# A change to a kernel

A Trainium2 kernel in raw Bass. Each change is traced through the code before it is run; then its result is given, and at the end why.

## The inputs

From the reference program:

~~~python
kernel_name = 'mk_prb_d1_jaxref_r8_3b4b7d'
~~~

The reference program's inputs, by name, type and shape:

~~~text
L0_attn_x: float32 [16, 512, 128]
L0_attn_Wq: float32 [128, 128]
L0_attn_bq: float32 [128]
L0_attn_Wk: float32 [128, 128]
L0_attn_bk: float32 [128]
L0_attn_Wv: float32 [128, 128]
L0_attn_bv: float32 [128]
L0_attn_Wo: float32 [128, 128]
L0_attn_bo: float32 [128]
L0_ffn_gate_w: float32 [32, 128]
L0_ffn_gate_bias: float32 [32]
L0_ffn_expert_gate: float32 [32, 64, 128]
L0_ffn_expert_up: float32 [32, 64, 128]
L0_ffn_expert_down: float32 [32, 128, 64]
L0_ffn_shared_gate: float32 [128, 128]
L0_ffn_shared_up: float32 [128, 128]
L0_ffn_shared_down: float32 [128, 128]
~~~

## The kernel

This version passes the check below. Parts that the changes do not touch are left out, as marked.

~~~python
from contextlib import ExitStack
import numpy as np
import concourse.bass as bass
from concourse import mybir
F32 = mybir.dt.float32
F32R = mybir.dt.float32r
ALU = mybir.AluOpType
ACT = mybir.ActivationFunctionType
AX = mybir.AxisListType
P = 128
B, S, D = 16, 512, 128
TILES = S // P
HEADS, DH = 16, 8
PER, GROUPS = 4, 4
E, I = 32, 64
N_GROUP, TOP_K = 4, 8
PER_GROUP = E // N_GROUP
ROUTED_SCALING = 2.5
EPS = 1e-5
WARM = 40
PAIRS = E // 2
UNITS = PAIRS + 1
NEVER = -3e38
PREP_INPUTS, PREP_LOGITS, PREP_WEIGHTS = 5, 6, 16
FINISH = 3
C_IDENT = 0
C_NEG_W = C_IDENT + P
C_NEG_Q = C_NEG_W + 1
C_NEG_K = C_NEG_Q + 1
C_NEG_AUX = C_NEG_K + 1
C_RANK = C_NEG_AUX + 1
C_POW = C_RANK + TILES * N_GROUP
C_MASK_Q = C_POW + TILES
C_MASK_K = C_MASK_Q + P
C_AUX = C_MASK_K + P
C_END = C_AUX + S
def rows_of(x_rows, b):
    return x_rows[:, bass.ds((b + 1) * TILES, TILES), :]
def expert_phase(nc, t, dram):
    with ExitStack() as ctx:
        def sb(name, shape, dt=F32):
            return ctx.enter_context(nc.sbuf_tensor(name, shape, dt))
        def psum(name, shape):
            return ctx.enter_context(nc.psum_tensor(name, shape, F32))
        def sem(name):
            return ctx.enter_context(nc.semaphore(name))
        x_rows, xt_hi, xt_lo, const = t["x_rows"], t["xt_hi"], t["xt_lo"], t["const"]
        ident = const[:, C_IDENT:C_IDENT + P]
        WIDE = PAIRS * P
        later = x_rows[:, 4 * TILES:(B + 2) * TILES, :].rearrange("p n d -> p (n d)")
        wg_raw, wu_raw, wd_raw = [later[:, n * (WIDE + P):(n + 1) * (WIDE + P)] for n in range(3)]
        wg_hi, wg_lo = sb("wg_hi", [P, WIDE + P], F32R), sb("wg_lo", [P, WIDE + P], F32R)
        wu_hi, wu_lo = sb("wu_hi", [P, WIDE + P], F32R), sb("wu_lo", [P, WIDE + P], F32R)
        wd_hi, wd_lo = sb("wd_hi", [P, WIDE + P], F32R), sb("wd_lo", [P, WIDE + P], F32R)
        gate_w = sb("gate_w", [P, E])
        gate_b = sb("gate_b", [P, TILES, E])
# ... lines 57 to 67 left out
        TG = TILES * N_GROUP
# ... lines 69 to 94 left out
        up_ps = [psum(f"up_ps{n}", [P, S]) for n in range(2)]
        spread_ps = [psum(f"spread_ps{n}", [P, S]) for n in range(2)]
        ffn_ps = psum("ffn_ps", [P, S])
        prep_ps = psum("prep_ps", [P, S])
        x_in = [sem("x_in0"), sem("x_in1")]
        const_in = sem("const_in")
        small_in = sem("small_in")
        pick_in = sem("pick_in")
        wg_in, wu_in, wd_in = sem("wg_in"), sem("wu_in"), sem("wd_in")
        zeroed = sem("zeroed")
        w_rounded = sem("w_rounded")
        w_split = sem("w_split")
        picked = sem("picked")
        has_var, has_rstd, has_xn = sem("has_var"), sem("has_rstd"), sem("has_xn")
        has_xt = sem("has_xt")
        has_w_row = sem("has_w_row")
        has_wt_round = sem("has_wt_round")
        step = sem("step")
        prep_full, prep_free = sem("prep_full"), sem("prep_free")
        gate_full, gate_free = sem("gate_full"), sem("gate_free")
        up_full, up_free = sem("up_full"), sem("up_free")
        spread_full, spread_free = sem("spread_full"), sem("spread_free")
        ffn_free = sem("ffn_free")
        hi_full, hi_used = sem("hi_full"), sem("hi_used")
        lo_full, lo_used = sem("lo_full"), sem("lo_used")
        PREP_USES, PREP_EARLY = 4, 3
        block = ctx.enter_context(nc.Block())
        @block.sync
        def _(sp):
            sp.dma_start(rows_of(x_rows, 0), dram["x"][:, 0:TILES, :]).then_inc(x_in[0], 16)
            sp.dma_start(const[:, :], dram["const"]).then_inc(const_in, 16)
            sp.dma_start(gate_w[:, :], dram["gate_w"]).then_inc(small_in, 16)
            sp.dma_start(gate_b[:, :, :], dram["gate_b"]).then_inc(small_in, 16)
            sp.dma_start(bo[:, :], dram["bo"]).then_inc(small_in, 16)
            sp.dma_start(wg_raw, dram["wg"]).then_inc(wg_in, 16)
            sp.dma_start(wu_raw, dram["wu"]).then_inc(wu_in, 16)
            sp.dma_start(wd_raw, dram["wd"]).then_inc(wd_in, 16)
            sp.dma_start(rows_of(x_rows, 1), dram["x"][:, TILES:2 * TILES, :]).then_inc(x_in[1], 16)
            for n in range(4):
                sp.dma_start(pick_raw[n][0:2 * E, :], dram["pick"][:, n * S:(n + 1) * S]).then_inc(pick_in, 16)
            sp.wait_ge(w_split, 3)
            with sp.Fori(1, B // 2) as it:
                for half in range(2):
                    sp.wait_ge(x_in[half], it * 16)
                    b = it * 2 + half
                    sp.dma_start(rows_of(x_rows, b), dram["x"][:, bass.ds(b * TILES, TILES), :]).then_inc(x_in[half], 16)
            sp.wait_ge(x_in[0], B // 2 * 16)
            sp.dma_start(rows_of(x_rows, B), dram["x"][:, 0:TILES, :]).then_inc(x_in[0], 16)
        @block.gpsimd
        def _(pool):
            for d in range(3):
                pool.memset(beats[d][:, :, :], 0.0).then_inc(zeroed, 1)
            for n in range(2):
                pool.memset(weighted[n][:, :], 0.0).then_inc(zeroed, 1)
                pool.memset(w_hi[n][:, :].bitcast(F32), 0.0).then_inc(zeroed, 1)
                pool.memset(w_lo[n][:, :].bitcast(F32), 0.0).then_inc(zeroed, 1)
            pool.memset(x_rows[:, 0:TILES, :], 0.0).then_inc(zeroed, 1)
            pool.wait_ge(const_in, 16)
            def inverse_deviation(count):
                pool.wait_ge(has_var, count)
                pool.tensor_tensor(rstd[:, :], var_eps[:, :], const[:, C_POW:C_POW + TILES], ALU.pow).then_inc(has_rstd, 1)
            inverse_deviation(1)
            pool.wait_ge(w_rounded, 2)
            pool.tensor_tensor(wu_lo[:, :], wu_raw, wu_hi[:, :].bitcast(F32), ALU.subtract).then_inc(w_split, 1)
            pool.wait_ge(w_rounded, 3)
            pool.tensor_tensor(wd_lo[:, :], wd_raw, wd_hi[:, :].bitcast(F32), ALU.subtract).then_inc(w_split, 1)
            with pool.Fori(0, B // 2) as it:
                for half in range(2):
                    for u in range(UNITS):
                        k = half * UNITS + u
                        done = it * (2 * UNITS) + k
                        pool.wait_ge(hi_full, done + 3)
                        pool.wait_ge(lo_used, done + 2)
                        pool.tensor_tensor(w_lo[k % 2][:, :], weighted[k % 2][:, :], w_hi[k % 2][:, :].bitcast(F32), ALU.subtract).then_inc(lo_full, 1)
                        if u == 0:
                            inverse_deviation(it * 2 + half + 2)
        @block.scalar
        def _(act):
# ... lines 173 to 176 left out
            def copy_inputs(n, splits):
                if splits is not None:
                    act.wait_ge(has_xt, splits)
                act.wait_ge(prep_full, n)
                act.copy(xt_raw[:, :], prep_ps[:, :]).then_inc(prep_free, 1)
            def gate_tanh(n):
                act.wait_ge(prep_full, n)
                act.activation(th[:, :, :].rearrange("p t e -> p (t e)"), prep_ps[:, 0:TILES * E], ACT.Tanh, scale=0.5).then_inc(prep_free, 1)
            def round_weights(n):
                act.wait_ge(prep_full, n)
                act.copy(wt_round[:, :], prep_ps[0:2 * E, :]).then_inc(has_wt_round, 1)
            copy_inputs(1, None)
            gate_tanh(2)
            act.wait_ge(wg_in, 16)
            act.copy(wg_hi[:, :], wg_raw).then_inc(w_rounded, 1)
            act.wait_ge(wu_in, 16)
            act.copy(wu_hi[:, :], wu_raw).then_inc(w_rounded, 1)
            act.wait_ge(small_in, 48)
            act.wait_ge(pick_in, 64)
            for n in range(4):
                act.copy(pick[:, 4 * n:4 * n + 4, :].rearrange("p a b -> p (a b)"), pick_raw[n][0:2 * E, :]).then_inc(picked, 1)
            act.wait_ge(wd_in, 16)
            act.copy(wd_hi[:, :], wd_raw).then_inc(w_rounded, 1)
            round_weights(3)
            act.wait_ge(picked, 4)
            def round_weighted(done, b, u, slot):
                if u == 1:
                    act.wait_ge(up_free, done + 2)
                elif u == 0:
                    act.wait_ge(spread_free, b * PAIRS + 2)
                else:
                    act.wait_ge(spread_free, b * PAIRS + u + 1)
                act.wait_ge(hi_used, done + 1)
                act.wait_ge(lo_full, done + 1)
                act.copy(w_hi[slot][:, :], weighted[slot][:, :]).then_inc(hi_full, 1)
            def finish_ffn(b):
                act.wait_ge(lo_used, (b + 1) * UNITS + 3)
                act.wait_ge(prep_free, (b + 1) * PREP_USES + 1)
                act.activation(ffn_t[:, :], ffn_ps[:, :], ACT.Identity, bias=bo[:, 0:1]).then_inc(ffn_free, 1)
            with act.Fori(0, B // 2) as it:
                for half in range(2):
                    b = it * 2 + half
                    uses = b * PREP_USES + PREP_EARLY
                    for u in range(UNITS):
                        k = half * UNITS + u
                        done = it * (2 * UNITS) + k
                        if u == 2:
                            finish_ffn(b - 1)
                        act.wait_ge(gate_full, done + 1)
                        act.wait_ge(up_free, done + 1)
                        act.activation(silu[k % 2][:, :], gate_ps[k % 2][:, :], ACT.Silu).then_inc(gate_free, 1)
                        round_weighted(done, b, u, (k + 1) % 2)
                        if u == PREP_INPUTS:
                            copy_inputs(uses + 2, b + 1)
                        if u == PREP_LOGITS:
                            gate_tanh(uses + 3)
                        if u == PREP_WEIGHTS:
                            round_weights(uses + 4)
            round_weighted(B * UNITS, B, 0, (B * UNITS + 1) % 2)
            finish_ffn(B - 1)
        @block.vector
        def _(dve):
            V = nc.vector
# ... lines 240 to 243 left out
            def then(instruction):
                instruction.then_inc(step, 1)
                count[1] += 1
                dve.wait_ge(step, count[0] + count[1])
            def variance(b):
                rows = rows_of(x_rows, b)
                for i in range(TILES):
                    last = V.bn_stats(stats[:, i, :], rows[:, i, :])
                then(last)
                V.memset(spare[:, :], 0.0)
                for i in range(TILES):
                    last = V.bn_aggr(mean_var[:, i, :], stats[:, i, :])
                then(last)
                V.tensor_scalar(var_eps[:, :], mean_var[:, :, 1], EPS, None, ALU.add).then_inc(has_var, 1)
            def normalise(b, n):
                rows = rows_of(x_rows, b)
                dve.wait_ge(has_rstd, n)
                for i in range(TILES):
                    last = V.tensor_scalar(xn[:, i, :], rows[:, i, :], mean_var[:, i, 0:1], rstd[:, i:i + 1], ALU.subtract, ALU.mult)
                last.then_inc(has_xn, 1)
            def split_inputs(b, n):
                dve.wait_ge(prep_free, n)
                at = bass.ds(b * S, S)
                then(V.tensor_copy(xt_hi[:, at], xt_raw[:, :]))
                V.tensor_tensor(xt_lo[:, at], xt_raw[:, :], xt_hi[:, at].bitcast(F32), ALU.subtract).then_inc(has_xt, 1)
            def grp(a):
                return a[:, :, :].rearrange("p t (g e) -> p (t g) e", g=N_GROUP)
            def score_experts(n):
                dve.wait_ge(prep_free, n)
                then(V.tensor_scalar(scores[:, :, :], th[:, :, :], 0.5, 0.5, ALU.mult, ALU.add))
                then(V.tensor_tensor(choice[:, :, :], scores[:, :, :], gate_b[:, :, :], ALU.add))
            def pair_off():
                c = grp(choice)
                V.tensor_tensor(hi1[:, :, :], c[:, :, 0:4], c[:, :, 4:8], ALU.max)
                then(V.tensor_tensor(lo1[:, :, :], c[:, :, 0:4], c[:, :, 4:8], ALU.min))
                V.tensor_tensor(hi2[:, :, :], hi1[:, :, 0:2], hi1[:, :, 2:4], ALU.max)
                V.tensor_tensor(lo2a[:, :, :], hi1[:, :, 0:2], hi1[:, :, 2:4], ALU.min)
                then(V.tensor_tensor(lo2b[:, :, :], lo1[:, :, 0:2], lo1[:, :, 2:4], ALU.max))
                then(V.tensor_tensor(lo2[:, :, :], lo2a[:, :, :], lo2b[:, :, :], ALU.max))
            def group_scores():
                V.tensor_tensor(hi3[:, :], hi2[:, :, 0], hi2[:, :, 1], ALU.max)
                V.tensor_tensor(lo3a[:, :], hi2[:, :, 0], hi2[:, :, 1], ALU.min)
                then(V.tensor_tensor(lo3b[:, :], lo2[:, :, 0], lo2[:, :, 1], ALU.max))
                then(V.tensor_tensor(lo3[:, :], lo3a[:, :], lo3b[:, :], ALU.max))
                then(V.tensor_tensor(group_score[:, :, :].rearrange("p t g -> p (t g)"), hi3[:, :], lo3[:, :], ALU.add))
            def choose_groups():
                g = group_score
                for d in (1, 2, 3):
                    last = V.tensor_tensor(beats[d - 1][:, :, d:N_GROUP], g[:, :, 0:N_GROUP - d], g[:, :, d:N_GROUP], ALU.is_ge)
                then(last)
                for d in (1, 2, 3):
                    last = V.tensor_tensor(net[d - 1][:, :, :], beats[d - 1][:, :, d:N_GROUP + d], beats[d - 1][:, :, 0:N_GROUP], ALU.subtract)
                then(last)
                then(V.tensor_tensor(net[0][:, :, :], net[0][:, :, :], net[1][:, :, :], ALU.add))
                then(V.tensor_tensor(net[0][:, :, :], net[0][:, :, :], net[2][:, :, :], ALU.add))
            def mask_groups():
                rank = const[:, C_RANK:C_RANK + TG].rearrange("p (t g) -> p t g", t=TILES)
                then(V.tensor_tensor(group_on[:, :, :], net[0][:, :, :], rank, ALU.is_ge))
                on = group_on[:, :, :].rearrange("p t g -> p (t g)").unsqueeze(2).to_broadcast([P, TG, PER_GROUP])
                then(V.tensor_tensor(grp(masked), grp(choice), on, ALU.mult))
                then(V.tensor_scalar(masked[:, :, :], masked[:, :, :], 0.0, None, ALU.add))
            def choose_experts():
                for i in range(TILES):
                    last = V.max(top8[:, i, :], masked[:, i, :])
                then(last)
            def mark_experts():
                V.memset(spare[:, :], 0.0)
                for i in range(TILES):
                    last = V.match_replace(taken[:, i, :], top8[:, i, :], masked[:, i, :], NEVER)
                then(last)
                then(V.tensor_tensor(chosen[:, :, :], taken[:, :, :], masked[:, :, :], ALU.not_equal))
                then(V.tensor_tensor(chosen[:, :, :], chosen[:, :, :], scores[:, :, :], ALU.mult))
            def weigh_experts():
                then(V.tensor_reduce(w_sum[:, :], chosen[:, :, :], AX.X, ALU.add))
                then(V.tensor_scalar(w_sum[:, :], w_sum[:, :], 1e-20, None, ALU.add))
                then(V.reciprocal(w_sum[:, :], w_sum[:, :]))
                then(V.tensor_scalar(w_sum[:, :], w_sum[:, :], ROUTED_SCALING, None, ALU.mult))
                over = w_sum[:, :].unsqueeze(2).to_broadcast([P, TILES, E])
                for n in range(2):
                    last = V.tensor_tensor(w_row[:, :, n, :], chosen[:, :, :], over, ALU.mult)
                last.then_inc(has_w_row, 1)
            def split_weights(n):
                dve.wait_ge(has_wt_round, n)
                V.scalar_tensor_tensor(wt[:, :], wt_round[:, :].bitcast(F32), const[0:2 * E, C_NEG_W:C_NEG_W + 1],
                                       prep_ps[0:2 * E, :], ALU.mult, ALU.add).then_inc(prep_free, 1)
            def add_output(b):
                dve.wait_ge(prep_full, (b + 1) * PREP_USES + PREP_EARLY + 1)
                rows = rows_of(x_rows, b)
                V.tensor_tensor(rows, prep_ps[:, :].rearrange("p (t d) -> p t d", t=TILES), rows, ALU.add).then_inc(prep_free, 1)
            dve.wait_ge(const_in, 16)
            dve.wait_ge(zeroed, 10)
            dve.wait_ge(x_in[0], 16)
            variance(0)
# ... lines 337 to 342 left out
            steps_each = count[1]
            dve.wait_ge(w_rounded, 1)
            V.tensor_tensor(wg_lo[:, :], wg_raw, wg_hi[:, :].bitcast(F32), ALU.subtract).then_inc(w_split, 1)
            split_weights(1)
            with dve.Fori(0, B // 2) as it:
                for half in range(2):
# ... lines 349 to 351 left out
                    count[1] = 0
                    for u in range(UNITS):
                        k = half * UNITS + u
                        done = it * (2 * UNITS) + k
                        dve.wait_ge(up_full, done + 1)
                        dve.wait_ge(gate_free, done + 3)
                        if u == 0:
                            dve.wait_ge(lo_full, done + 2)
                            V.tensor_tensor(weighted[k % 2][:, :], up_ps[k % 2][:, :], silu[k % 2][:, :], ALU.mult).then_inc(up_free, 1)
                        else:
                            V.tensor_tensor(hidden[k % 2][:, :], up_ps[k % 2][:, :], silu[k % 2][:, :], ALU.mult).then_inc(up_free, 1)
                            pair = b * PAIRS + u - 1
                            dve.wait_ge(up_free, done + 3)
                            dve.wait_ge(spread_full, pair + 1)
                            dve.wait_ge(lo_full, done + 2)
                            V.tensor_tensor(weighted[k % 2][:, :], spread_ps[(u - 1) % 2][:, :], hidden[k % 2][:, :], ALU.mult).then_inc(spread_free, 1)
                        if u == FINISH:
# ... lines 369 to 396 left out
        def _(pe):
            def transpose_inputs(n, use):
                pe.wait_ge(has_xn, n)
                pe.wait_ge(prep_free, use + 1)
                for i in range(TILES):
                    last = pe.transpose(prep_ps[:, i * P:(i + 1) * P], xn[:, i, :], ident)
                last.then_inc(prep_full, 1)
            def route(use):
                pe.wait_ge(prep_free, use + 1)
                for i in range(TILES):
                    last = pe.matmul(prep_ps[:, i * E:(i + 1) * E], xt_raw[:, i * P:(i + 1) * P], gate_w[:, :], start=True, stop=True)
                last.then_inc(prep_full, 1)
            def transpose_weights(n, use):
                pe.wait_ge(has_w_row, n)
                pe.wait_ge(prep_free, use + 1)
                for i in range(TILES):
                    last = pe.matmul(prep_ps[0:2 * E, i * P:(i + 1) * P], w_row[:, i, :, :].rearrange("p a e -> p (a e)"), ident, start=True, stop=True)
                last.then_inc(prep_full, 1)
            def transpose_output(b):
                pe.wait_ge(ffn_free, b + 2)
                pe.wait_ge(prep_free, (b + 1) * PREP_USES + PREP_EARLY + 1)
                for i in range(TILES):
                    last = pe.transpose(prep_ps[:, i * P:(i + 1) * P], ffn_t[:, i * P:(i + 1) * P], ident)
                last.then_inc(prep_full, 1)
            def project(out, hi, lo, u, x_hi, x_lo):
                at = slice(u * P, (u + 1) * P)
                pe.matmul(out[:, :], hi[:, at], x_hi, start=True, stop=False)
                pe.matmul(out[:, :], hi[:, at], x_lo, start=False, stop=False)
                return pe.matmul(out[:, :], lo[:, at], x_hi, start=False, stop=True)
            def down_hi(done, b, u, slot):
                if u == 0:
                    pe.wait_ge(ffn_free, b + 1)
                pe.wait_ge(hi_full, done + 1)
                at = slice(u * P, (u + 1) * P)
                pe.matmul(ffn_ps[:, :], wd_hi[:, at], w_hi[slot][:, :], start=u == 0, stop=False)
                pe.matmul(ffn_ps[:, :], wd_lo[:, at], w_hi[slot][:, :], start=False, stop=False).then_inc(hi_used, 1)
            def down_lo(done, u, slot):
                pe.wait_ge(lo_full, done + 1)
                pe.matmul(ffn_ps[:, :], wd_hi[:, u * P:(u + 1) * P], w_lo[slot][:, :], start=False, stop=u == UNITS - 1).then_inc(lo_used, 1)
            pe.wait_ge(const_in, 16)
            transpose_inputs(1, 0)
            pe.wait_ge(small_in, 48)
            route(1)
            transpose_weights(1, 2)
            pe.wait_ge(w_split, 3)
            pe.wait_ge(picked, 4)
            pe.wait_ge(zeroed, 10)
            pe.matmul(ffn_ps[:, :], wd_hi[:, 0:P], w_hi[0][:, :], start=True, stop=False)
            with pe.Fori(0, B // 2) as it:
                for half in range(2):
                    b = it * 2 + half
                    uses = b * PREP_USES + PREP_EARLY
                    x_hi, x_lo = xt_hi[:, bass.ds(b * S, S)], xt_lo[:, bass.ds(b * S, S)]
                    pe.wait_ge(has_xt, b + 1)
                    for u in range(UNITS):
                        k = half * UNITS + u
                        done = it * (2 * UNITS) + k
                        down_lo(done, (u - 3) % UNITS, (k + 1) % 2)
                        pe.wait_ge(gate_free, done + 1)
                        project(gate_ps[k % 2], wg_hi, wg_lo, u, x_hi, x_lo).then_inc(gate_full, 1)
                        if u == FINISH:
                            transpose_output(b - 1)
                        pe.wait_ge(up_free, done + 1)
                        project(up_ps[k % 2], wu_hi, wu_lo, u, x_hi, x_lo).then_inc(up_full, 1)
                        if u:
                            pair = b * PAIRS + u - 1
                            if u == 1:
                                pe.wait_ge(prep_free, uses + 1)
                            pe.wait_ge(spread_free, pair + 1)
                            pe.matmul(spread_ps[(u - 1) % 2][:, :], pick[:, u - 1, :], wt[:, :], start=True, stop=True).then_inc(spread_full, 1)
                        down_hi(done, b, (u - 2) % UNITS, k % 2)
                        if u == PREP_INPUTS:
                            transpose_inputs(b + 2, uses + 1)
# ... lines 470 to 473 left out
            for n in range(3):
                down_lo(B * UNITS + n, UNITS - 3 + n, (n + 1) % 2)
                if n < 2:
                    down_hi(B * UNITS + n, B - 1, UNITS - 2 + n, n)
            transpose_output(B - 1)
def attention_phase(nc, t, dram):
    with ExitStack() as ctx:
        def sb(name, shape, dt=F32):
            return ctx.enter_context(nc.sbuf_tensor(name, shape, dt))
        def psum(name, shape):
            return ctx.enter_context(nc.psum_tensor(name, shape, F32))
        def sem(name):
            return ctx.enter_context(nc.semaphore(name))
        x_rows, xt_hi, xt_lo, const = t["x_rows"], t["xt_hi"], t["xt_lo"], t["const"]
        ident = const[:, C_IDENT:C_IDENT + P]
        GW = GROUPS * P
        weights = sb("weights", [P, 2 * PER, S])
        wq_raw, wk_raw, wv_raw = weights[:, 0, :], weights[:, 1, :], weights[:, 2, 0:D]
        aux_raw, aux_const = weights[0:3, 4:6, :], weights[0:3, 6:8, :]
        wq = [sb("wq_hi", [D, GW], F32R), sb("wq_lo", [D, GW], F32R)]
        wk = [sb("wk_hi", [D, GW], F32R), sb("wk_lo", [D, GW], F32R)]
        aux = sb("aux", [3, 2, GW], F32R)
        aux_rows = sb("aux_rows", [3, S], F32R)
        masks = sb("masks", [P, 2, P], F32R)
        ident_r = sb("ident_r", [P, P], F32R)
        wv = [sb("wv_hi", [D, D], F32R), sb("wv_lo", [D, D], F32R)]
        wo, bv = sb("wo", [D, D]), sb("bv", [P, D])
        x_seq = [sb("x_seq_hi", [D, S], F32R), sb("x_seq_lo", [D, S], F32R)]
        rounded = sb("rounded", [P, S], F32R)
        q_rows = [sb(f"q_rows{g}", [P, S], F32R) for g in range(2)]
        qm_rows = [sb(f"qm_rows{g}", [P, S], F32R) for g in range(2)]
        k_rows = [sb(f"k_rows{g}", [P, S], F32R) for g in range(2)]
        k_apart = [sb(f"k_apart{g}", [P, PER, S], F32R) for g in range(GROUPS)]
        neg_max = [sb(f"neg_max{n}", [P, TILES, PER]) for n in range(2)]
# ... lines 508 to 518 left out
        weights_in = sem("weights_in")
        zeroed = sem("zeroed")
        weights_scaled, aux_summed, aux_rounded = sem("weights_scaled"), sem("aux_summed"), sem("aux_rounded")
        weights_rounded, weights_split = sem("weights_rounded"), sem("weights_split")
        ones_set = sem("ones_set")
        seq_in = sem("seq_in")
        misc_full, misc_free = sem("misc_full"), sem("misc_free")
# ... lines 526 to 534 left out
        MISC_EARLY, MISC_GROUP, MISC_SEQ = 6, 3, 3 * GROUPS + 1
        MAXIMA = [(3, (0, 1)), (3, (2, 3)), (2, (0, 1)), (2, (2, 3)), (1, (0, 1, 2, 3)), (0, (0, 1, 2, 3))]
        SCORES = [(0, (j,)) for j in range(PER)] + [(1, (j,)) for j in range(PER)] + [(2, (0, 1)), (2, (2, 3)), (3, (0, 1, 2, 3))]
        NM, NS = len(MAXIMA), len(SCORES)
        scored = [4, 8, 10, 11]
        block = ctx.enter_context(nc.Block())
        @block.sync
        def _(sp):
            for dst, name in ((aux_raw, "aux_bias"), (aux_const, "aux_const"), (wk_raw, "wk"), (wq_raw, "wq"), (wv_raw, "wv"),
                              (wo[:, :], "wo"), (bv[:, :], "bv")):
                sp.dma_start(dst, dram[name]).then_inc(weights_in, 16)
            def load_sequence(b):
                for dst, src in zip(x_seq, (xt_hi, xt_lo)):
                    sp.dma_start(dst[:, :].bitcast(F32), src[:, bass.ds(b * S, S)].bitcast(F32)).then_inc(seq_in, 16)
            load_sequence(0)
            with sp.Fori(0, B) as b:
                sp.wait_ge(misc_full, b * MISC_SEQ + MISC_EARLY + MISC_GROUP + 2)
                load_sequence(b + 1)
                sp.wait_ge(result_full, b + 2)
                sp.dma_start(dram["out"][:, bass.ds(b * TILES, TILES), :], result[:, :, :]).then_inc(result_out, 16)
            sp.wait_ge(result_out, (B + 2) * 16)
            sp.wait_ge(seq_in, (B + 1) * 32)
        @block.gpsimd
        def _(pool):
            pool.memset(max_cols[:, :, :].bitcast(F32), 0.0).then_inc(zeroed, 1)
            pool.memset(values[:, :, :, :], 0.0).then_inc(zeroed, 1)
            pool.memset(heads_out[:, :, :], 0.0).then_inc(zeroed, 1)
            pool.memset(sums_t[:, :], 1.0).then_inc(zeroed, 1)
            pool.wait_ge(zeroed, 4)
            pool.memset(values[:, :, :, DH:DH + 1], 1.0).then_inc(ones_set, 1)
            for g in range(GROUPS):
                pool.memset(k_apart[g][:, :, :].bitcast(F32), 0.0).then_inc(zeroed, 1)
        @block.scalar
        def _(act):
            act.sem_inc(score_free, 2)
            act.sem_inc(sums_moved, 1)
            act.wait_ge(weights_in, 7 * 16)
            act.mul(wq_raw, wq_raw, DH ** -0.5).then_inc(weights_scaled, 1)
            act.copy(ident_r[:, :], ident)
            act.copy(masks[:, :, :].rearrange("p a b -> p (a b)"), const[:, C_MASK_Q:C_MASK_Q + 2 * P])
            act.copy(aux_rows[:, :], const[0:3, C_AUX:C_AUX + S])
            act.copy(wk[0][:, :], wk_raw)
            act.copy(wv[0][:, :], wv_raw)
            act.wait_ge(weights_scaled, 1)
            act.copy(wq[0][:, :], wq_raw).then_inc(weights_rounded, 1)
            act.wait_ge(aux_summed, 1)
            act.copy(aux[:, :, :], aux_const).then_inc(aux_rounded, 1)
            def round_projection(misc):
                act.wait_ge(misc_full, misc + 1)
                act.copy(rounded[:, :], misc_ps[:, :]).then_inc(qk_rounded, 1)
            def set_apart(g, split):
                act.wait_ge(misc_free, split)
                for j in (2, 3):
                    rows = slice(32 * j, 32 * j + 32)
                    last = act.copy(k_apart[g][rows, j, :], k_rows[g % 2][rows, :].bitcast(F32))
                last.then_inc(last_apart, 1)
            def move_heads(b):
                act.wait_ge(heads_turned, b + 1)
                act.copy(heads_out_t[:, :], sums_ps[:, :]).then_inc(heads_moved, 1)
            act.wait_ge(zeroed, 8)
            for n in range(4):
                round_projection(n)
                if n % 2:
                    set_apart(n // 2, n + 1)
            with act.Fori(0, B) as b:
                misc0 = b * MISC_SEQ + MISC_EARLY
                for g in range(GROUPS):
                    n = b * GROUPS + g
                    misc = misc0 + g * MISC_GROUP
                    for i, (kb, heads) in enumerate(SCORES):
# ... lines 605 to 615 left out
                        if i == (5 if g else 6):
                            set_apart((g + 2) % GROUPS, misc + 2)
                        if i == 8:
                            round_projection(misc + 1)
                    act.wait_ge(weights_free, (n + 1) * TILES + 2)
                    act.copy(sums_t[:, :], sums_ps[:, :]).then_inc(sums_moved, 1)
            move_heads(B)
        @block.vector
        def _(dve):
            V = nc.vector
            dve.sem_inc(misc_free, 1)
            dve.sem_inc(max_free, 2)
            dve.sem_inc(result_out, 32)
            dve.wait_ge(weights_in, 7 * 16)
            V.scalar_tensor_tensor(aux_const[:, 0, :], aux_raw[:, 0, :], DH ** -0.5, aux_const[:, 0, :], ALU.mult, ALU.add)
            V.tensor_tensor(aux_const[:, 1, :], aux_raw[:, 1, :], aux_const[:, 1, :], ALU.add).then_inc(aux_summed, 1)
            dve.wait_ge(weights_rounded, 1)
            for raw, (hi, lo) in ((wq_raw, wq), (wk_raw, wk), (wv_raw, wv)):
                V.tensor_tensor(lo[:, :], raw, hi[:, :].bitcast(F32), ALU.subtract)
            dve.wait_ge(aux_summed, 1)
            dve.wait_ge(aux_rounded, 1)
            V.scalar_tensor_tensor(aux[:, :, :], aux[:, :, :].bitcast(F32), const[0:3, C_NEG_AUX:C_NEG_AUX + 1],
                                   aux_const, ALU.mult, ALU.add).then_inc(weights_split, 1)
            def split_projection(out, neg, n):
                dve.wait_ge(qk_rounded, n + 1)
                V.scalar_tensor_tensor(out[:, :], rounded[:, :].bitcast(F32), const[:, neg:neg + 1],
                                       misc_ps[:, :], ALU.mult, ALU.add).then_inc(misc_free, 1)
            def maximum(g, n, i):
                qb, heads = MAXIMA[i]
                dve.wait_ge(max_full, n * NM + i + 1)
                keys = (qb + 1) * P
                if len(heads) == 2:
                    rows = max_ps[i % 2][:, :, 0:keys]
                else:
                    rows = max_ps[i % 2][:, :, :].rearrange("p a s -> p (a s)")[:, 0:PER * keys].rearrange("p (h k) -> p h k", k=keys)
                V.tensor_reduce(neg_max[g % 2][:, qb, heads[0]:heads[-1] + 1], rows, AX.X, ALU.max, negate=True).then_inc(max_free, 1)
            def split_maxima(g, n):
                cols = max_cols[:, :, :].rearrange("p t (h r) -> p t h r", r=32)
                dve.wait_ge(max_free, (n + 1) * NM + 2)
                V.tensor_copy(cols[:, :, :, 28], neg_max[g % 2][:, :, :]).then_inc(max_high, 1)
                dve.wait_ge(max_high, n + 1)
                V.tensor_tensor(cols[:, :, :, 29], neg_max[g % 2][:, :, :], cols[:, :, :, 28].bitcast(F32), ALU.subtract).then_inc(max_split, 1)
            def move_values(misc):
                dve.wait_ge(misc_full, misc + 1)
                bias = bv[:, :].rearrange("p (h d) -> p h d", d=DH).unsqueeze(1).to_broadcast([P, TILES, HEADS, DH])
                V.tensor_tensor(values[:, :, :, 0:DH], misc_ps[:, :].rearrange("p (t h d) -> p t h d", t=TILES, d=DH), bias, ALU.add).then_inc(misc_free, 1)
            def add_maxima(g, misc):
                dve.wait_ge(misc_full, misc + 1)
                V.tensor_tensor(qm_rows[g % 2][:, :], misc_ps[:, :], q_rows[g % 2][:, :].bitcast(F32), ALU.add).then_inc(misc_free, 1)
            def set_apart(g, split):
                dve.wait_ge(misc_free, split)
                for j in (0, 1):
                    rows = slice(32 * j, 32 * j + 32)
                    last = V.tensor_copy(k_apart[g][rows, j, :], k_rows[g % 2][rows, :].bitcast(F32))
                last.then_inc(first_apart, 1)
            def divide(g, n):
                dve.wait_ge(sums_turned, n + 1)
                turned = sums_ps[:, :].rearrange("p (t h r) -> p t h r", t=TILES, r=32)
                V.reciprocal(divisor[:, :, :], turned[:, :, :, DH]).then_inc(has_divisor, 1)
                dve.wait_ge(has_divisor, n + 1)
                out = heads_out[:, :, g * 32:(g + 1) * 32].rearrange("p t (h d) -> p t h d", d=DH)
                V.tensor_tensor(out, turned[:, :, :, 0:DH], divisor[:, :, :].unsqueeze(3).to_broadcast([P, TILES, PER, DH]), ALU.mult).then_inc(divided, 1)
            def add_up(b):
                dve.wait_ge(projected, b + 1)
                dve.wait_ge(result_out, (b + 1) * 16)
                V.tensor_tensor(result[:, :, :], sums_ps[:, :].rearrange("p (t d) -> p t d", t=TILES),
                                rows_of(x_rows, b - 1), ALU.add).then_inc(result_full, 1)
            dve.wait_ge(zeroed, 8)
            for n in range(4):
                split_projection((k_rows, q_rows)[n % 2][n // 2], (C_NEG_K, C_NEG_Q)[n % 2], n)
                if n % 2 == 0:
                    set_apart(n // 2, n + 2)
            for i in range(NM):
                maximum(0, 0, i)
            split_maxima(0, 0)
            add_maxima(0, 4)
            maximum(1, 1, 0)
            maximum(1, 1, 1)
            dve.wait_ge(ones_set, 1)
            move_values(5)
            with dve.Fori(0, B) as b:
                misc0 = b * MISC_SEQ + MISC_EARLY
                for g in range(GROUPS):
                    n = b * GROUPS + g
                    misc = misc0 + g * MISC_GROUP
                    new = g % 2
                    divide((g + 3) % GROUPS, n)
                    maximum(g + 1, n + 1, 2)
                    if g == 0:
                        maximum(g + 1, n + 1, 3)
                    dve.wait_ge(first_apart, n + 1)
                    dve.wait_ge(last_apart, n + 1)
                    split_projection(k_rows[new], C_NEG_K, n * 2 + 4)
                    if g == 0:
                        add_up(b)
                    else:
                        maximum(g + 1, n + 1, 3)
                    set_apart((g + 2) % GROUPS, misc + 2)
                    maximum(g + 1, n + 1, 4)
                    split_projection(q_rows[new], C_NEG_Q, n * 2 + 5)
                    maximum(g + 1, n + 1, 5)
                    split_maxima(g + 1, n + 1)
                    add_maxima((g + 1) % GROUPS, misc + 2)
                    maximum(g + 2, n + 2, 0)
                    maximum(g + 2, n + 2, 1)
                move_values(misc0 + GROUPS * MISC_GROUP)
            divide(GROUPS - 1, B * GROUPS)
            add_up(B)
        @block.tensor
        def _(pe):
            pe.sem_inc(weights_free, 2)
            def turn_sums(n):
                pe.wait_ge(sums_moved, n + 1)
                for i in range(TILES):
                    last = pe.transpose(sums_ps[:, i * P:(i + 1) * P], sums_t[:, i * P:(i + 1) * P], ident)
                last.then_inc(sums_turned, 1)
            def scores(g, n, i):
                kb, heads = SCORES[i]
                pe.wait_ge(score_free, n * NS + i + 1)
                cols = S - kb * P
                out = score_ps[i % 2][:, 0:len(heads) * cols].rearrange("p (h c) -> p h c", c=cols)
                for h, head in enumerate(heads):
                    pe.matmul(out[:, h, :], k_apart[g][:, head, kb * P:(kb + 1) * P], qm_rows[g % 2][:, kb * P:], start=h == 0, stop=False)
                pe.matmul(out[:, :, 0:P], ident_r[:, :], masks[:, 1, :].unsqueeze(1).to_broadcast([P, len(heads), P]), start=False, stop=True).then_inc(score_full, 1)
            def turn_heads(b):
                pe.wait_ge(divided, b * GROUPS + 1)
                for i in range(TILES):
                    last = pe.transpose(sums_ps[:, i * P:(i + 1) * P], heads_out[:, i, :], ident)
                last.then_inc(heads_turned, 1)
            def project_output(b):
                pe.wait_ge(heads_moved, b + 1)
                for i in range(TILES):
                    at = slice(i * P, (i + 1) * P)
                    last = pe.matmul(sums_ps[:, at], heads_out_t[:, at], wo[:, :], start=True, stop=True)
                last.then_inc(projected, 1)
            def three_passes(out, lhs, rhs, stop=False):
                pe.matmul(out, lhs[0], rhs[0], start=True, stop=False)
                pe.matmul(out, lhs[0], rhs[1], start=False, stop=False)
                return pe.matmul(out, lhs[1], rhs[0], start=False, stop=stop)
            def project(w, which, g, misc):
                at = slice(g * P, (g + 1) * P)
                pe.wait_ge(misc_free, misc + 1)
                three_passes(misc_ps[:, :], [w[0][:, at], w[1][:, at]], [x_seq[0][:, :], x_seq[1][:, :]])
                pe.matmul(misc_ps[:, :], aux[:, which, at], aux_rows[:, :], start=False, stop=True).then_inc(misc_full, 1)
            def maxima(g, n, i):
                qb, heads = MAXIMA[i]
                pe.wait_ge(max_free, n * NM + i + 1)
                keys = (qb + 1) * P
                each = S // keys
                for a in range(len(heads) // each):
                    out = max_ps[i % 2][:, a, 0:each * keys].rearrange("p (h k) -> p h k", k=keys)
                    for h in range(each):
                        pe.matmul(out[:, h, :], q_rows[g % 2][:, qb * P:(qb + 1) * P], k_apart[g][:, heads[a * each + h], 0:keys], start=h == 0, stop=False)
                    last = pe.matmul(out[:, :, qb * P:keys], ident_r[:, :], masks[:, 0, :].unsqueeze(1).to_broadcast([P, each, P]), start=False, stop=True)
                last.then_inc(max_full, 1)
            def turn_maxima(n, misc):
                pe.wait_ge(max_split, n + 1)
                pe.wait_ge(misc_free, misc + 1)
                for i in range(TILES):
                    last = pe.matmul(misc_ps[:, i * P:(i + 1) * P], max_cols[:, i, :], ident_r[:, :], start=True, stop=True)
                last.then_inc(misc_full, 1)
            def project_values(misc):
                pe.wait_ge(misc_free, misc + 1)
                for i in range(TILES):
                    at = slice(i * P, (i + 1) * P)
                    out = misc_ps[:, at]
                    last = three_passes(out, [x_seq[0][:, at], x_seq[1][:, at]], [wv[0][:, :], wv[1][:, :]], stop=True)
                last.then_inc(misc_full, 1)
            def multiply(g, n, kb):
                pe.wait_ge(score_free, n * NS + scored[kb] + 2)
                for j in range(PER):
                    last = pe.matmul(sums_ps[32 * j:32 * j + 32, kb * P:], values[:, kb, g * PER + j, :],
                                     weights[:, (kb * PER + j) % (2 * PER), 0:S - kb * P], start=kb == 0, stop=kb == TILES - 1)
                last.then_inc(weights_free, 1)
            for _ in range(WARM):
                pe.matmul(misc_ps[:, :], xt_hi[:, 0:P], xt_hi[:, 0:S], start=True, stop=True)
            pe.wait_ge(weights_split, 1)
            pe.wait_ge(zeroed, 8)
            pe.wait_ge(seq_in, 32)
            for g in range(2):
                project(wk, 1, g, 2 * g)
                project(wq, 0, g, 2 * g + 1)
            pe.wait_ge(misc_free, 3)
            pe.wait_ge(first_apart, 1)
            pe.wait_ge(last_apart, 1)
            for i in range(NM):
                maxima(0, 0, i)
            turn_maxima(0, 4)
            pe.wait_ge(misc_free, 5)
            pe.wait_ge(first_apart, 2)
            pe.wait_ge(last_apart, 2)
            for i in range(2):
                maxima(1, 1, i)
            project_values(5)
            with pe.Fori(0, B) as b:
                misc0 = b * MISC_SEQ + MISC_EARLY
                for g in range(GROUPS):
                    n = b * GROUPS + g
                    misc = misc0 + g * MISC_GROUP
                    pe.wait_ge(misc_free, misc if g == 0 else misc + 1)
                    new = (g + 2) % GROUPS
                    def project_keys():
                        if g == 2:
                            pe.wait_ge(seq_in, (b + 2) * 32)
                        project(wk, 1, new, misc)
                    scores(g, n, 0)
                    scores(g, n, 1)
                    if g:
                        project_keys()
                    turn_sums(n)
                    maxima((g + 1) % GROUPS, n + 1, 2)
                    scores(g, n, 2)
                    scores(g, n, 3)
                    maxima((g + 1) % GROUPS, n + 1, 3)
                    if g == 0:
                        turn_heads(b)
# ... lines 832 to 839 left out
                    scores(g, n, 6)
                    maxima((g + 1) % GROUPS, n + 1, 4)
                    if g == 0:
                        pe.wait_ge(result_full, b + 1)
                        pe.wait_ge(misc_free, misc + 1)
                        multiply(g, n, 0)
                    scores(g, n, 7)
                    project(wq, 0, new, misc + 1)
                    scores(g, n, 8)
                    multiply(g, n, 1)
                    scores(g, n, 9)
                    maxima((g + 1) % GROUPS, n + 1, 5)
                    scores(g, n, 10)
                    multiply(g, n, 2)
                    pe.wait_ge(misc_free, misc + 3)
                    pe.wait_ge(first_apart, n + 3)
                    pe.wait_ge(last_apart, n + 3)
                    maxima(new, n + 2, 0)
                    turn_maxima(n + 1, misc + 2)
                    maxima(new, n + 2, 1)
                    multiply(g, n, 3)
                project_values(misc0 + GROUPS * MISC_GROUP)
# ... lines 862 to 864 left out
def constants():
# ... lines 866 to 869 left out
    row = p % 32
    c[(row >= 20) & (row < 28), C_NEG_Q] = -1
    c[(row >= 12) & (row < 20), C_NEG_K] = -1
    c[1, C_NEG_AUX] = -1
    c[:, C_RANK:C_RANK + TILES * N_GROUP] = 2 - np.tile(np.arange(N_GROUP), TILES)
    c[:, C_POW:C_POW + TILES] = -0.5
    c[:, C_MASK_Q:C_MASK_Q + P] = np.where(p[None, :] > p[:, None], -1e30, 0)
    c[:, C_MASK_K:C_MASK_K + P] = np.where(p[:, None] > p[None, :], -1e30, 0)
    c[0:2, C_AUX:] = 1
    c[2, C_AUX:] = np.arange(S)
    return c
def attention_constants():
# ... lines 882 to 894 left out
def program(nc, dram, phases=2):
    with ExitStack() as ctx:
        def sb(name, shape, dt=F32):
            return ctx.enter_context(nc.sbuf_tensor(name, shape, dt))
        t = {
            "x_rows": sb("x_rows", [P, (B + 2) * TILES, D]),
            "xt_hi": sb("xt_hi", [P, (B + 1) * S], F32R),
            "xt_lo": sb("xt_lo", [P, (B + 1) * S], F32R),
            "const": sb("const", [P, C_END]),
        }
        expert_phase(nc, t, dram)
        if phases == 2:
            attention_phase(nc, t, dram)
        else:
            with ExitStack() as c2:
                done = c2.enter_context(nc.semaphore("done"))
                block = c2.enter_context(nc.Block())
                @block.sync
                def _(sp):
                    sp.dma_start(dram["out"], t["x_rows"][:, TILES:(B + 1) * TILES, :]).then_inc(done, 16)
                    sp.wait_ge(done, 16)
def layout(a):
    f = {k: np.asarray(v) for k, v in a.items()}
# ... lines 918 to 922 left out
    def padded(w, starts):
        out = np.zeros((w.shape[0], HEADS, 32), np.float32)
        for at in starts:
            out[:, :, at:at + DH] = w.reshape(-1, HEADS, DH)
        return out.reshape(-1, HEADS * 32)
# ... lines 928 to 948 left out
def build(nc, arrays, phases=2):
    dram = {n: nc.dram_tensor("in_" + n, a.shape, mybir.dt.from_np(a.dtype), kind="ExternalInput").ap() for n, a in arrays.items()}
    dram["x"] = dram["x"].rearrange("(n p) d -> p n d", p=P)
    dram["out"] = nc.dram_tensor("out", (B, S, D), F32, kind="ExternalOutput").ap().rearrange("b (n p) d -> p (b n) d", p=P)
    program(nc, dram, phases)
def kernel(**inputs):
    import concourse.bacc as bacc
    from concourse.bass_utils import run_bass_kernel_spmd
    nc = bacc.Bacc("TRN2", target_bir_lowering=False, num_devices=1)
    arrays = {n: np.ascontiguousarray(a) for n, a in layout(inputs).items()}
    build(nc, arrays)
    r = run_bass_kernel_spmd(nc, [{"in_" + n: a for n, a in arrays.items()}], core_ids=[0])
    return r.results[0]["out"]
~~~

## The check

Each version is built for the chip and then run in the instruction-level simulator with its race detector on. The run must end, and the outputs must be finite and agree with the reference within bounds. A version can fail by a data race, a semaphore race, a deadlock, NaN or inf, wrong values, a read of memory that it has not written, or a refusal by the build. The simulator fills memory that was never written with NaN and refuses most reads of bytes that still belong to an earlier tile.

## Change 1, to the kernel above

~~~diff
--- before.py
+++ after.py
@@ -104,6 +104,7 @@
         zeroed = sem("zeroed")
         w_rounded = sem("w_rounded")
         w_split = sem("w_split")
+        wd_split = sem("wd_split")
         picked = sem("picked")
         has_var, has_rstd, has_xn = sem("has_var"), sem("has_rstd"), sem("has_xn")
         has_xt = sem("has_xt")
@@ -132,7 +133,8 @@
             sp.dma_start(rows_of(x_rows, 1), dram["x"][:, TILES:2 * TILES, :]).then_inc(x_in[1], 16)
             for n in range(4):
                 sp.dma_start(pick_raw[n][0:2 * E, :], dram["pick"][:, n * S:(n + 1) * S]).then_inc(pick_in, 16)
-            sp.wait_ge(w_split, 3)
+            sp.wait_ge(w_split, 2)
+            sp.wait_ge(wd_split, 1)
             with sp.Fori(1, B // 2) as it:
                 for half in range(2):
                     sp.wait_ge(x_in[half], it * 16)
@@ -157,7 +159,7 @@
             pool.wait_ge(w_rounded, 2)
             pool.tensor_tensor(wu_lo[:, :], wu_raw, wu_hi[:, :].bitcast(F32), ALU.subtract).then_inc(w_split, 1)
             pool.wait_ge(w_rounded, 3)
-            pool.tensor_tensor(wd_lo[:, :], wd_raw, wd_hi[:, :].bitcast(F32), ALU.subtract).then_inc(w_split, 1)
+            pool.tensor_tensor(wd_lo[:, :], wd_raw, wd_hi[:, :].bitcast(F32), ALU.subtract).then_inc(wd_split, 1)
             with pool.Fori(0, B // 2) as it:
                 for half in range(2):
                     for u in range(UNITS):
@@ -426,6 +428,8 @@
             def down_hi(done, b, u, slot):
                 if u == 0:
                     pe.wait_ge(ffn_free, b + 1)
+                if u == UNITS - 2:
+                    pe.wait_ge(wd_split, 1)
                 pe.wait_ge(hi_full, done + 1)
                 at = slice(u * P, (u + 1) * P)
                 pe.matmul(ffn_ps[:, :], wd_hi[:, at], w_hi[slot][:, :], start=u == 0, stop=False)
@@ -438,9 +442,10 @@
             pe.wait_ge(small_in, 48)
             route(1)
             transpose_weights(1, 2)
-            pe.wait_ge(w_split, 3)
+            pe.wait_ge(w_split, 2)
             pe.wait_ge(picked, 4)
             pe.wait_ge(zeroed, 10)
+            pe.wait_ge(w_rounded, 3)
             pe.matmul(ffn_ps[:, :], wd_hi[:, 0:P], w_hi[0][:, :], start=True, stop=False)
             with pe.Fori(0, B // 2) as it:
                 for half in range(2):
@@ -451,9 +456,9 @@
                     for u in range(UNITS):
                         k = half * UNITS + u
                         done = it * (2 * UNITS) + k
-                        down_lo(done, (u - 3) % UNITS, (k + 1) % 2)
                         pe.wait_ge(gate_free, done + 1)
                         project(gate_ps[k % 2], wg_hi, wg_lo, u, x_hi, x_lo).then_inc(gate_full, 1)
+                        down_lo(done, (u - 3) % UNITS, (k + 1) % 2)
                         if u == FINISH:
                             transpose_output(b - 1)
                         pe.wait_ge(up_free, done + 1)
@@ -569,16 +574,16 @@
             act.sem_inc(score_free, 2)
             act.sem_inc(sums_moved, 1)
             act.wait_ge(weights_in, 7 * 16)
+            act.copy(wk[0][:, :], wk_raw).then_inc(weights_rounded, 1)
             act.mul(wq_raw, wq_raw, DH ** -0.5).then_inc(weights_scaled, 1)
+            act.wait_ge(aux_summed, 1)
+            act.copy(aux[:, :, :], aux_const).then_inc(aux_rounded, 1)
+            act.copy(aux_rows[:, :], const[0:3, C_AUX:C_AUX + S]).then_inc(ones_set, 1)
+            act.wait_ge(weights_scaled, 1)
+            act.copy(wq[0][:, :], wq_raw).then_inc(weights_rounded, 1)
             act.copy(ident_r[:, :], ident)
             act.copy(masks[:, :, :].rearrange("p a b -> p (a b)"), const[:, C_MASK_Q:C_MASK_Q + 2 * P])
-            act.copy(aux_rows[:, :], const[0:3, C_AUX:C_AUX + S])
-            act.copy(wk[0][:, :], wk_raw)
-            act.copy(wv[0][:, :], wv_raw)
-            act.wait_ge(weights_scaled, 1)
-            act.copy(wq[0][:, :], wq_raw).then_inc(weights_rounded, 1)
-            act.wait_ge(aux_summed, 1)
-            act.copy(aux[:, :, :], aux_const).then_inc(aux_rounded, 1)
+            act.copy(wv[0][:, :], wv_raw).then_inc(weights_rounded, 1)
             def round_projection(misc):
                 act.wait_ge(misc_full, misc + 1)
                 act.copy(rounded[:, :], misc_ps[:, :]).then_inc(qk_rounded, 1)
@@ -630,12 +635,14 @@
             V.scalar_tensor_tensor(aux_const[:, 0, :], aux_raw[:, 0, :], DH ** -0.5, aux_const[:, 0, :], ALU.mult, ALU.add)
             V.tensor_tensor(aux_const[:, 1, :], aux_raw[:, 1, :], aux_const[:, 1, :], ALU.add).then_inc(aux_summed, 1)
             dve.wait_ge(weights_rounded, 1)
-            for raw, (hi, lo) in ((wq_raw, wq), (wk_raw, wk), (wv_raw, wv)):
-                V.tensor_tensor(lo[:, :], raw, hi[:, :].bitcast(F32), ALU.subtract)
+            V.tensor_tensor(wk[1][:, :], wk_raw, wk[0][:, :].bitcast(F32), ALU.subtract)
             dve.wait_ge(aux_summed, 1)
             dve.wait_ge(aux_rounded, 1)
             V.scalar_tensor_tensor(aux[:, :, :], aux[:, :, :].bitcast(F32), const[0:3, C_NEG_AUX:C_NEG_AUX + 1],
                                    aux_const, ALU.mult, ALU.add).then_inc(weights_split, 1)
+            for n, raw, (hi, lo) in ((2, wq_raw, wq), (3, wv_raw, wv)):
+                dve.wait_ge(weights_rounded, n)
+                V.tensor_tensor(lo[:, :], raw, hi[:, :].bitcast(F32), ALU.subtract).then_inc(weights_split, 1)
             def split_projection(out, neg, n):
                 dve.wait_ge(qk_rounded, n + 1)
                 V.scalar_tensor_tensor(out[:, :], rounded[:, :].bitcast(F32), const[:, neg:neg + 1],
@@ -681,17 +688,20 @@
                 V.tensor_tensor(result[:, :, :], sums_ps[:, :].rearrange("p (t d) -> p t d", t=TILES),
                                 rows_of(x_rows, b - 1), ALU.add).then_inc(result_full, 1)
             dve.wait_ge(zeroed, 8)
-            for n in range(4):
-                split_projection((k_rows, q_rows)[n % 2][n // 2], (C_NEG_K, C_NEG_Q)[n % 2], n)
-                if n % 2 == 0:
-                    set_apart(n // 2, n + 2)
-            for i in range(NM):
-                maximum(0, 0, i)
+            for g in range(2):
+                split_projection(k_rows[g], C_NEG_K, 2 * g)
+                set_apart(g, 2 * g + 2)
+                if g:
+                    maximum(0, 0, 2)
+                    maximum(0, 0, 3)
+                split_projection(q_rows[g], C_NEG_Q, 2 * g + 1)
+                maximum(0, 0, 4 * g)
+                maximum(0, 0, 4 * g + 1)
             split_maxima(0, 0)
             add_maxima(0, 4)
             maximum(1, 1, 0)
             maximum(1, 1, 1)
-            dve.wait_ge(ones_set, 1)
+            dve.wait_ge(ones_set, 2)
             move_values(5)
             with dve.Fori(0, B) as b:
                 misc0 = b * MISC_SEQ + MISC_EARLY
@@ -790,22 +800,29 @@
             for _ in range(WARM):
                 pe.matmul(misc_ps[:, :], xt_hi[:, 0:P], xt_hi[:, 0:S], start=True, stop=True)
             pe.wait_ge(weights_split, 1)
-            pe.wait_ge(zeroed, 8)
+            pe.wait_ge(ones_set, 2)
             pe.wait_ge(seq_in, 32)
-            for g in range(2):
-                project(wk, 1, g, 2 * g)
-                project(wq, 0, g, 2 * g + 1)
+            project(wk, 1, 0, 0)
+            pe.wait_ge(weights_split, 2)
+            project(wq, 0, 0, 1)
             pe.wait_ge(misc_free, 3)
             pe.wait_ge(first_apart, 1)
             pe.wait_ge(last_apart, 1)
-            for i in range(NM):
-                maxima(0, 0, i)
+            project(wk, 1, 1, 2)
+            maxima(0, 0, 0)
+            maxima(0, 0, 1)
+            maxima(0, 0, 2)
+            maxima(0, 0, 3)
+            project(wq, 0, 1, 3)
+            maxima(0, 0, 4)
+            maxima(0, 0, 5)
             turn_maxima(0, 4)
             pe.wait_ge(misc_free, 5)
             pe.wait_ge(first_apart, 2)
             pe.wait_ge(last_apart, 2)
             for i in range(2):
                 maxima(1, 1, i)
+            pe.wait_ge(weights_split, 3)
             project_values(5)
             with pe.Fori(0, B) as b:
                 misc0 = b * MISC_SEQ + MISC_EARLY
~~~

### Trace

1. The hunks in order.
   - New semaphore `wd_split`; sync waits `w_split` 2 and `wd_split` 1 instead of `w_split` 3.
   - Pool's `wd_lo` subtract increments `wd_split`.
   - `down_hi` waits `wd_split` 1 at `u == UNITS - 2`.
   - PE preamble: `w_split` 2, plus `w_rounded` 3 before the seed matmul on `wd_hi`.
   - `down_lo` moves behind the gate projection (`ffn_ps`, `w_lo`, `lo_used`).
   - Attention scalar setup: reordered copies; `weights_rounded` now reaches 3; `aux_rows` increments `ones_set`.
   - Attention vector setup: `wk` and aux split first, then `wq` and `wv`; `weights_split` reaches 3.
   - Vector prologue: `maximum` calls interleaved with `split_projection`; `ones_set` waited at 2.
   - PE prologue: `zeroed` 8 becomes `ones_set` 2; `project` and `maxima` interleaved; `weights_split` 2 and 3 waited.

2. `w_split` and `wd_split`. The increments of `w_split` are now DVE's `wg_lo` and Pool's `wu_lo`, total 2, so a wait for 2 needs both. `wd_split` has one increment, value 1. Does sync overwrite `wd_raw` too early? Its readers are the scalar copy to `wd_hi` and Pool's subtract. Pool waits `w_rounded` 3, which the scalar copy gives, so `wd_split` 1 covers both. The `wg_raw` and `wu_raw` readers are covered likewise through `w_rounded` 1 and 2.

3. Can PE read `wd_lo` before Pool writes it? The only reader is `down_hi`. At b=0, u=0 the unit is (0-2)%17 = 15 = `UNITS - 2`, so the wait sits in the very first `down_hi`. Unit 16 follows at u=1 and unit 0 at u=2, on the same engine behind it. `down_lo` and the seed matmul read only `wd_hi`, guarded by `w_rounded` 3, the third of three scalar increments. The seed's `w_hi[0]` has `zeroed` 10. Closed.

4. `down_lo` after the gate projection. The initial values are in left-out lines, but the counts fix them: Pool's iteration d waits `lo_used` d+2, given by `down_lo` at PE iteration d+1, so `lo_used` starts at 0. `down_lo` at d uses the unit of d-3 under `lo_full` d+1, so `lo_full` starts at 3. `gate_free` d+1 before a gate projection into a two-slot buffer needs the silu of d-2, a start of 2.

5. Does the move close a cycle? PE at iteration d now needs silu d-2 before `down_lo(d)`. Scalar at d-2 needs `up_free` d-1, and `lo_full` and `hi_used` of earlier counts. When its u is 2 it first runs `finish_ffn`, waiting `lo_used` b*17+3. That is `down_lo` at u=2 of the same b. PE reaches it after the gate wait at u=2, which needs silu of u=0, issued before `finish_ffn`. At u=4 PE needs silu of u=2, which follows `finish_ffn`; its `down_lo` is already issued. DVE at d needs Pool d-2, which needs `down_lo` d-1 and `round_weighted` at d-1. Both depend on silu no later than d-1, whose gate projection the move does not delay. No cycle; for example, at d=10 the chain goes to `down_lo` 9, silu 7.

6. Did anything rely on `gate_full` implying `down_lo` done? Pool's `w_lo` write waits `lo_used`; the scalar read of `ffn_ps` waits `lo_used`; `w_hi` writes wait `hi_used`. None uses `gate_full`. `ffn_ps` and `gate_ps` are separate full-bank tensors, so a `start=True` in one does not clear the other's has-written bits (the Trainium skill, PSUM page, puts the zero region at one bank). At u=2 `down_lo` of unit 16 still precedes `down_hi` of unit 0 with `start=True`, which waits `ffn_free` b+1. The last trip and the tail loop keep their order.

7. Attention scalar setup. `wk[0]` gives `weights_rounded` 1, `wq[0]` gives 2, `wv[0]` gives 3. DVE reads `wk_raw` after 1, `wq_raw` after 2 (the in-place `mul` precedes the `wq[0]` copy, through `weights_scaled`), and `wv_raw` after 3. Scalar waits `aux_summed`, which DVE issues needing only `weights_in`; DVE then waits `aux_rounded`, which scalar gives before anything needing DVE again. No deadlock.

8. Who covers the unincremented `wk[1]`? The aux operation behind it on DVE gives `weights_split` 1. The Trainium skill's PSUM page states that the vector queue is strict FIFO, and the two instructions run on that one engine, so the later completion covers the earlier. `wk[0]` reaches PE through DVE's wait. `wq` is covered by `weights_split` 2 and `wv` by 3.

9. `aux_rows`, `ident_r` and `masks`. `aux_rows` increments `ones_set`; Pool's ones memset gives the other, total 2, so PE's wait for 2 needs both. `ident_r` and `masks` are now copied after `wq[0]` with no increment. PE first reads them in `maxima(0, 0, 0)`, behind `last_apart` 1, which scalar gives from `set_apart` after all these copies on its FIFO. Ordered.

10. The dropped `zeroed` 8 on PE. `sums_t`, `values` and `heads_out` are set in Pool's first four memsets; Pool waits `zeroed` 4 before the `ones_set` memset, so `ones_set` 2 covers them, including the `turn_sums(0)` read that a pre-incremented `sums_moved` lets through. `k_apart` needs the last four: DVE and scalar both wait `zeroed` 8 before their `set_apart`, and PE waits `first_apart` and `last_apart` before each first use. `max_cols` comes through `max_split`.

11. The prologue by hand, `misc_free` starting at 1, `max_free` at 2. Project misc 0 needs 1; scalar rounds, DVE splits: `misc_free` 2, `first_apart` 1. Misc 1 needs 2; split gives 3; scalar `set_apart(0, 2)` gives `last_apart` 1. PE passes and issues misc 2 (needs 3), then maxima 0 and 1 (needs 1, 2). DVE runs maximum 0, 1: `max_free` 4. Maxima 2, 3 need 3, 4: met. DVE splits n=2 (`qk_rounded` 3, from misc 2): `misc_free` 4, then `set_apart(1, 4)`, then maximum 2, 3: `max_free` 6. PE misc 3 needs 4; maxima 4, 5 need 5, 6. DVE splits n=3: `misc_free` 5, then maximum 4, 5: `max_free` 8, which `split_maxima` waits for as 1*6+2. The indices `4 * g`, `4 * g + 1` give 0, 1 and 4, 5, so `max_full` is waited 1 to 6 in order.

12. Overwrites there. `rounded` is rewritten for misc 2 only after `misc_full` 3, whose project waited `misc_free` 3, the end of DVE's n=1 read. `misc_ps` has the same guard. `q_rows[0]` is complete at `misc_free` 3 before maxima. `turn_maxima(0, 4)` waits `misc_free` 5 and `max_split` 1. The softmax writes into `weights` follow `score_full`, which follows PE's `weights_split` 3, so the raw weights are read by then.

13. Weighing. No new operand form appears, and the change adds one extra semaphore. The riskiest accesses are PE's reads of `ident_r` and `masks` and the `sums_t` read after the dropped wait; `last_apart` 1 and `ones_set` 2 close them. The left-out lines are only initial counts and loop bodies the change does not touch. The forecast is that the version passes.

Verdict before the run: it passes the check (chance of passing: 92 in 100).

### Result

The version passed the check.

## Why change 1 passed

A near version failed with a data race:

~~~text
RaceCondition: Single-core race (core 0)
READ(wd_hi) without proper synchronization with prior op WRITE(wd_hi) which is Activation instruction #9, but this READ is only synchronized with Activation instructions through #8.
Prior Instruction I-345 : ACT TensorCopy wait:S[wd_in]>=16 out=[dt.float32r@wd_hi_set:[[2176, 128], [1, 2176]]] in=[dt.float32@x_rows_set+6400:[[9216, 128], [1, 2176]]]  update:S[w_rounded]++1
[cut]
~~~

From that version to this one:

~~~diff
--- before.py
+++ after.py
@@ -446,4 +446,5 @@
             pe.wait_ge(picked, 4)
             pe.wait_ge(zeroed, 10)
+            pe.wait_ge(w_rounded, 3)
             pe.matmul(ffn_ps[:, :], wd_hi[:, 0:P], w_hi[0][:, :], start=True, stop=False)
             with pe.Fori(0, B // 2) as it:
~~~

The easiest place to break was the seed matmul, `pe.matmul(ffn_ps[:, :], wd_hi[:, 0:P], w_hi[0][:, :], start=True, stop=False)`. Before the change, `pe.wait_ge(w_split, 3)` ordered it after the `wd_hi` copy indirectly. The third increment came from Pool's `wd_lo` subtract, which waits `w_rounded` 3.

Moving that increment to `wd_split` leaves `w_split` 2, which vouches only for `wg` and `wu`. `picked` 4 does not help, because the four pick copies are issued before the `wd_hi` copy. By the printed scalar order that copy is the ninth and the last pick copy the eighth, matching the message: synchronized "through #8", writer "instruction #9".

`pe.wait_ge(w_rounded, 3)`, the only differing line, supplies the missing order. The message's reader is cut off; it is likely the seed matmul, the first PE read of `wd_hi`.

The rule comes from the message: a read must be synchronized with the write of its bytes. `wd_lo` needs its own wait. `if u == UNITS - 2:` places `wd_split` 1 in the first `down_hi`, since (0-2)%17 = 15.

The moved `down_lo` keeps its own counts. In attention, `ones_set` 2 and the `first_apart` and `last_apart` waits cover what `zeroed` 8 gave PE. Behaviour on the chip: not run.

The trace in hindsight. Step 3 decided it: it names the seed matmul, its `wd_hi` read and `w_rounded` 3, the pair the near version's message likely reports. The counts recomputed in steps 4, 5, 10 and 11 hold.

Step 13 is false in "only initial counts and loop bodies": printed uses show that `gate_ps`, `misc_ps`, `values` and `sums_t` are also declared in left-out lines.

Step 4 infers, from the printed waits, start values that are set in left-out lines. Step 6 takes `gate_ps` as a full bank without its declaration. Step 12 places the softmax writes after `score_full` in a left-out body. Step 8 rests on a strict FIFO queue; that a later completion covers an earlier instruction is its inference. The pass reports no fault at these places in the simulator, and settles nothing about the chip.

To carry over. When one producer's increment moves off a shared semaphore, list everything the old count ordered, including buffers covered only through that producer's own waits (here `wd_hi` behind `wd_lo`), and find a remaining wait for the first read of each.
